# A change to a kernel

A Trainium2 kernel in raw Bass. Each change is traced through the code before it is run; then its result is given, and at the end why.

## The inputs

From the reference program:

~~~python
kernel_name = 'mk_seq_postln_d1_jaxref_r4_234f24'
~~~

The reference program's inputs, by name, type and shape:

~~~text
L0_attn_x: float32 [8, 512, 256]
L0_attn_Wq: float32 [256, 256]
L0_attn_Wk: float32 [256, 256]
L0_attn_Wv: float32 [256, 512]
L0_attn_Wg: float32 [256, 512]
L0_attn_Wo: float32 [512, 256]
L0_attn_gn_weight: float32 [128]
L0_ffn_w_gate: int32 [768, 256]
L0_ffn_w_up: int32 [768, 256]
L0_ffn_w_down: int32 [256, 768]
~~~

## The kernel

This version passes the check below. Parts that the changes do not touch are left out, as marked.

~~~python
from contextlib import ExitStack
import numpy as np
import concourse.bass as bass
from concourse import mybir
F32 = mybir.dt.float32
F32R = mybir.dt.float32r
I32 = mybir.dt.int32
ALU = mybir.AluOpType
ACT = mybir.ActivationFunctionType
P = 128
D = 256
KD = D // P
H = 4
DK = 64
DV = 128
V = H * DV
HID = 768
HB = HID // P
SEQ = 512
TS = SEQ // P
# ... lines 21 to 25 left out
FFN_LAG = 4
NATURAL = 2 * TS
def rope_tables():
    f32 = np.float32
    inv_freq = (f32(1.0) / np.power(f32(ROPE_BASE), np.arange(0, DK, 2, dtype=f32) / f32(DK))).astype(f32)
    angle = np.outer(np.arange(SEQ, dtype=f32), inv_freq).astype(f32)
    cos, sin = np.cos(angle).astype(np.float64), np.sin(angle).astype(np.float64)
    gamma = 1.0 - np.exp2(-5.0 - np.arange(H))
    steps = np.arange(SEQ) - SEQ // 2
    decay = np.stack([gamma ** steps[:, None] * DK ** -0.5, gamma ** -steps[:, None]], 1)
    full = decay[:, None, :, :, None] * np.stack([cos, sin], 1)[:, :, None, None]
    full = full.reshape(TS, P, 2, 2 * H, DK // 2).transpose(1, 0, 2, 3, 4)
    turned = (decay[:, 0, :, None, None] * np.stack([cos, sin], 1)[:, None]).reshape(2, 256, 2, 2, 2, DK // 2)
    by_row = np.empty((P, 2, 2, 2, 256))
    for a in range(2):
        for e in range(2):
            rows = slice(a * DK + e * (DK // 2), a * DK + (e + 1) * (DK // 2))
# ... lines 43 to 46 left out
def build_block(nc, xT, x, w_proj, w_o, gn, w_ffn, rope, rope_by_row, out):
    tokens = x.shape[0]
    NT = tokens // P
    NSEQ = NT // TS
    LAST = NT + DOWN_LAG + 2
    FIRST_LOOP = 3
    with ExitStack() as ctx:
# ... lines 54 to 57 left out
        def sem(name):
            return ctx.enter_context(nc.semaphore(name))
# ... lines 60 to 64 left out
        wo_hi = sb("wo_hi", [P, H, D], F32R)
        wo_lo = sb("wo_lo", [P, H, D], F32R)
        ident = sb("ident", [P, P])
        v_sb = sb("v_sb", [P, 2, V])
        state = sb("state", [P, 2, DV])
        x1T_hi = sb("x1T_hi", [P, 2, KD, 2 * P], F32R)
        x1T_lo = sb("x1T_lo", [P, 2, KD, 2 * P], F32R)
        wo_raw = sb("wo_raw", [P, H, D])
        wf_int = sb("wf_int", [P, NF], I32)
        rope_sb = sb("rope_sb", [P, TS, 2, 2 * H, DK // 2])
# ... lines 75 to 91 left out
        qk = sb("qk", [P, 2, 512])
        qkT = sb("qkT", [P, 4, P])
        attn = sb("attn", [P, H, P])
# ... lines 95 to 103 left out
        eps = sb("eps", [P, H])
        half_neg = sb("half_neg", [P, H])
# ... lines 106 to 109 left out
        ms = sb("ms", [P, 2, H])
        ms_eps = sb("ms_eps", [P, 2, H])
        rms = sb("rms", [P, 2, H])
# ... lines 113 to 130 left out
        def gate_up(w, k, kind, hb):
            at = (k * 2 + kind) * HID + hb * P
# ... lines 133 to 139 left out
        b_state = bank("b_state")
        b_ffn = [bank("b_ffn0"), bank("b_ffn1")]
        wp_in = [sem(f"wp_in{c}") for c in range(3 * KD)]
        wo_in, gn_in = sem("wo_in"), sem("gn_in")
        wf_in = [sem(f"wf_in{c}") for c in range(NFP)]
        rope_in = [sem(f"rope_in{t}") for t in range(TS)]
        rope_q_in = [sem(f"rope_q_in{r}") for r in range(2)]
        xT_in = [sem(f"xT_in{r}") for r in range(2)]
        x_in = [sem(f"x_in{r}") for r in range(2)]
        consts = sem("consts")
        wp_high, wp_split = sem("wp_high"), sem("wp_split")
        wo_scaled, wo_high, wo_split = sem("wo_scaled"), sem("wo_high"), sem("wo_split")
        filled, wf_high, wf_split = sem("filled"), sem("wf_high"), sem("wf_split")
        low_squared, wide_summed, wide_known = sem("low_squared"), sem("wide_summed"), sem("wide_known")
        xT_high, xT_split = sem("xT_high"), sem("xT_split")
        qk_done, v_done, g_done = sem("qk_done"), sem("v_done"), sem("g_done")
        rot_parts, rotated = sem("rot_parts"), sem("rotated")
        k_parts, q_cosines = sem("k_parts"), sem("q_cosines")
        q_parts, q_rotated = sem("q_parts"), sem("q_rotated")
        q_first_done, q_first_copied, q_first_turned = sem("q_first_done"), sem("q_first_copied"), sem("q_first_turned")
        qkT_done, qkT_kept = sem("qkT_done"), sem("qkT_kept")
# ... lines 161 to 167 stand in the diff
        z1_var, z1_rstd, x1_ready = sem("z1_var"), sem("z1_rstd"), sem("x1_ready")
        x1T_done, x1T_high, x1T_split = sem("x1T_done"), sem("x1T_high"), sem("x1T_split")
        x1_kept = sem("x1_kept")
        ffn_done = [sem(f"ffn_done{j}") for j in range(3)]
        silu_done = [sem(f"silu_done{j}") for j in range(3)]
        h_ready = [sem(f"h_ready{j}") for j in range(3)]
        h_high = [sem(f"h_high{j}") for j in range(3)]
        h_split = [sem(f"h_split{j}") for j in range(3)]
        down_done, z2_ready, z2_stats, z2_moments = sem("down_done"), sem("z2_ready"), sem("z2_stats"), sem("z2_moments")
        z2_var, z2_rstd, x2_ready = sem("z2_var"), sem("z2_rstd"), sem("x2_ready")
        stored = [sem(f"stored{r}") for r in range(2)]
        def half(h):
# ... lines 180 to 185 stand in the diff
            return head_bank(n, h % 2)[:, 256 + (h // 2) * DV:256 + (h // 2 + 1) * DV]
        def exists(n, lo=0):
            return not isinstance(n, int) or lo <= n < NT
        def is_slot(s, n):
            return isinstance(s, int) and s == n
        def ffn_slot(s):
            return not isinstance(s, int) or FFN_LAG <= s < NT + FFN_LAG
        def states_to(q, t):
            return 3 * q + min(t + 1, TS - 1)
        def row_bank(t, k):
            return b_rows[(5 * t + k) % 2]
        def without_down(s):
            return isinstance(s, int) and s <= DOWN_LAG
        def natural(s):
            return isinstance(s, int) and s < NATURAL
# ... lines 201 to 204 left out
        def qk_bank(s, t):
            return row_bank(t, 0 if natural(s) else 2)
        def v_bank(s, t):
            if not natural(s):
# ... lines 209 to 214 left out
        def down_bank(s, t):
            if isinstance(s, int) and s >= NT - 1:
                return b_rows[(1, 0, 1, 0, 1, 0, 1)[s - NT + 1]]
            return row_bank(t + 1, 1)
        def x1_bank(s, t):
            return b_state if isinstance(s, int) and s >= NT else b_ffn[(3 * t) % 2]
        def walk_and_drain(eng, slot, drain):
            for s in range(FIRST_LOOP * TS):
                slot(s, s // TS, s % TS, s + 2 < NT)
            with eng.Fori(FIRST_LOOP, NSEQ - 1) as q:
                for t in range(TS):
                    slot(TS * q + t, q, t, True)
            for s in range(NT - TS, NT):
                slot(s, s // TS, s % TS, s + 2 < NT)
            drain()
        def back(q, t, lag):
            d = t - lag
            return q + d // TS, d % TS
        block = ctx.enter_context(nc.Block())
        @block.sync
        def _(sp):
# ... lines 236 to 265 left out
            def slot(s, q, t):
                ring = t // 2
                pair = 2 * q + t // 2 + 2
                if natural(s) and t % 2 == 1 and not is_slot(s, 1):
                    sp.wait_ge(xT_split, s + 1)
                    load_xT(pair, ring)
                if not natural(s) and t % 2 == 0 and (not isinstance(s, int) or 2 * pair < NT):
# ... lines 273 to 275 left out
                if t % 2 == 0 and exists(m) and (not isinstance(s, int) or m + 4 < NT):
# ... lines 277 to 284 left out
            def drain():
                for s in range(NT, LAST):
                    slot(s, s // TS, s % TS)
                for r in range(2):
                    sp.wait_ge(stored[r], 16 * (NT // 2))
            walk_and_drain(sp, lambda s, q, t, ahead: slot(s, q, t), drain)
        @block.tensor
        def _(pe):
            def wait_bank(s, k, stages):
                n, banks = len(stages), 2 if len(stages) == len(row_stages) else 1
                for d in range(banks, 6 * n, banks):
                    back_slots, stage = divmod(k - d, n)
                    lag, read = stages[stage]
                    m = s + back_slots - lag
                    if exists(m):
                        pe.wait_ge(read, m + 1)
                        return
            row_stages = [(0, v_copied), (DOWN_LAG + 1, z2_ready), (0, rot_parts), (0, g_gated), (2, z1_ready)]
            first_row_stages = [row_stages[2], row_stages[1], row_stages[0], *row_stages[3:]]
            turn_stages = [(2, yT_split), (0, qkT_kept)]
            def split_product(dst, stat, mov, begun=False, more=False):
                n = len(stat)
                for i in range(n):
                    (sh, sl), (mh, ml) = stat[i], mov[i]
                    passes = [(sh, mh), (sh, ml), (sl, mh)]
                    passes = [p for p in passes if p[0] is not None and p[1] is not None]
                    for j, (a, b) in enumerate(passes):
                        mm = pe.matmul(dst, a, b, start=(i == 0 and j == 0 and not begun),
                                       stop=(i == n - 1 and j == len(passes) - 1 and not more),
                                   skip_group_check=begun or more)
                return mm
            def projection_passes(dst, stat, mov, whole):
                passes = [(sh if st == 0 else sl, mh if mt == 0 else ml)
                          for (sh, sl), (mh, ml) in zip(stat, mov) for st, mt in ((0, 0), (0, 1), (1, 0))]
                n = len(passes)
                for i in range(whole):
                    a, b = passes[i]
                    pe.matmul(dst[:], a, b, start=i == 0, stop=False, skip_group_check=True)
                for cols in (slice(0, 256), slice(256, 512)):
                    for i in range(whole, n):
                        a, b = passes[i]
                        mm = pe.matmul(dst[:, cols], a, b[:, cols], start=False, stop=i == n - 1,
                                       skip_group_check=True)
                return mm
            def turn_qk(s, q, t):
                if exists(s):
                    pe.wait_ge(rotated, s + 1)
                    wait_bank(s, 1, turn_stages)
                    for b in range(0 if natural(s) else 2, 4):
                        mm = pe.transpose(b_turn[:, b * P:(b + 1) * P], qk[:, t % 2, b * P:(b + 1) * P], ident[:])
                    mm.then_inc(qkT_done, 1)
            def project(s, q, t, c, done):
# ... lines 337 to 339 left out
                stat = [(xT_hi[:, ring, k, at:at + P], xT_lo[:, ring, k, at:at + P]) for k in range(KD)]
                mov = [(wp_hi[:, c, k, :], wp_lo[:, c, k, :]) for k in range(KD)]
                if c == (0 if natural(s) else 1):
# ... lines 343 to 345 left out
                elif without_down(s):
# ... lines 347 to 350 left out
                    elif c == 1:
                        pe.wait_ge(rot_parts, s)
                    if c == 2:
                        pe.wait_ge(v_copied, s + 1)
                elif natural(s):
# ... lines 356 to 358 left out
                dst = (qk_bank(s, t), v_bank(s, t), g_bank(s, t))[c]
                if is_slot(s, 0):
                    for k in range(KD):
                        pe.wait_ge(wp_high, KD * c + k + 1)
                        pe.matmul(dst[:], stat[k][0], mov[k][0], start=k == 0, stop=False, skip_group_check=True)
                        pe.matmul(dst[:], stat[k][1], mov[k][0], start=False, stop=False, skip_group_check=True)
                        pe.wait_ge(wp_split, KD * c + k + 1)
                        mm = pe.matmul(dst[:], stat[k][0], mov[k][1], start=False, stop=k == KD - 1,
                                       skip_group_check=True)
                elif natural(s):
                    mm = split_product(dst[:], stat, mov)
                else:
                    mm = projection_passes(dst, stat, mov, (None, 2, 3)[c])
                mm.then_inc(done, 1)
            def query_block(dst, pair, block):
                stat = [(wp_hi[:, 0, k, block * P:(block + 1) * P], wp_lo[:, 0, k, block * P:(block + 1) * P])
                        for k in range(KD)]
                mov = [(xT_hi[:, pair, k, :], xT_lo[:, pair, k, :]) for k in range(KD)]
                return split_product(dst[:, 0:256], stat, mov)
            def keys_and_queries(s, q, t):
                if not exists(s):
                    return
                ring, at = (t // 2) % 2, (t % 2) * P
                pe.wait_ge(xT_split, s + 1 if not has_q(s, t) else s + 3 if t % 2 else s + 2)
                wait_bank(s, 2, row_stages)
                dst = qk_bank(s, t)
                stat = [(xT_hi[:, ring, k, at:at + P], xT_lo[:, ring, k, at:at + P]) for k in range(KD)]
                mov = [(wp_hi[:, 0, k, 256:512], wp_lo[:, 0, k, 256:512]) for k in range(KD)]
                mm = split_product(dst[:, 256:512], stat, mov)
                if has_q(s, t):
                    mm = query_block(dst, *q_block(t))
                mm.then_inc(qk_done, 1)
                if is_slot(s, NATURAL):
                    pe.wait_ge(qkT_kept, s)
                    query_block(b_turn, 0, 0).then_inc(q_first_done, 1)
            def recall_and_score(s, q, t):
                def q_of(n, tn, h):
                    if natural(n):
                        return qkT[half(h), h // 2]
                    return qT[half(h), tn // 2, h // 2, (tn % 2) * P:(tn % 2 + 1) * P]
                n, (qn, tn) = s - 1, back(q, t, 1)
                if exists(n):
                    pe.wait_ge(qkT_kept, n + 1)
                    if is_slot(n, 2):
                        pe.wait_ge(y_ready, 1)
                    elif exists(n - 1) and not is_slot(n, 1):
                        pe.wait_ge(masked, n)
                        pe.wait_ge(y_ready, n)
                    if not natural(n):
                        pe.wait_ge(q_rotated, s - 8 if tn % 2 else s - 7)
# ... lines 409 to 419 stand in the diff
                if exists(n):
                    pe.wait_ge(x1_ready, n + 1)
                    if isinstance(s, int) and s >= NT:
                        pe.wait_ge(state_kept, 3 * NSEQ)
                        pe.wait_ge(x1T_split, n)
                    elif ffn_slot(s - 1):
                        pe.wait_ge(h_ready[1], s - FFN_LAG)
                    else:
                        pe.wait_ge(y_ready, 2)
                    dst = x1_bank(s, t)
                    for k in range(KD):
                        mm = pe.transpose(dst[:, k * P:(k + 1) * P], x1[:, tn, k * P:(k + 1) * P], ident[:])
                    mm.then_inc(x1T_done, 1)
            def retain(s, q, t):
                n, (qn, tn) = s - 1, back(q, t, 1)
                if not exists(n):
                    return
                pe.wait_ge(masked, n + 1)
                pe.wait_ge(v_copied, n + 1)
                for h in range(H):
                    mm = pe.matmul(o_of(n, h), attn[:, h, :], v_sb[:, tn % 2, h * DV:(h + 1) * DV],
                                   start=False, stop=True, skip_group_check=True)
                mm.then_inc(o_done, 1)
            def update_state(s, q, t):
                n, (qn, tn) = s - 1, back(q, t, 1)
                if exists(n) and tn < TS - 1:
                    if tn == 0 and exists(n - 2):
# ... lines 447 to 457 stand in the diff
                if exists(n):
                    pe.wait_ge(y_ready, n + 1)
                    wait_bank(s, 0, turn_stages)
                    if is_slot(s, NATURAL):
                        pe.wait_ge(q_first_copied, 1)
                    for h in range(H):
                        mm = pe.transpose(b_turn[:, h * P:(h + 1) * P], y[:, h * P:(h + 1) * P], ident[:])
                    mm.then_inc(yT_done, 1)
            def gate_up_block(s, q, t, j, wide):
                if not ffn_slot(s):
                    return
                f, ring = s - FFN_LAG, ((t - FFN_LAG) // 2) % 2
# ... lines 470 to 475 stand in the diff
                    pe.wait_ge(h_ready[j + 1], f)
                mov = [(x1T_hi[:, ring, k, :], x1T_lo[:, ring, k, :]) for k in range(KD)]
                for kind in range(2):
                    stat = [(gate_up(wf_hi, k, kind, hb), gate_up(wf_lo, k, kind, hb) if wide else None)
                            for k in range(KD)]
                    mm = split_product(dst[:, kind * 256:(kind + 1) * 256], stat, mov)
                mm.then_inc(ffn_done[j], 1)
            def attention_out(s, q, t):
                n = s - 2
                if exists(n):
                    pe.wait_ge(yT_split, n + 1)
                    if is_slot(s, 2):
                        pe.wait_ge(wo_split, 1)
                    if without_down(s):
                        pe.wait_ge(rot_parts, s + 1)
                    elif is_slot(s, NT) or is_slot(s, NT + 1):
                        pe.wait_ge(z2_ready, s - DOWN_LAG)
                    else:
                        wait_bank(s, 4, first_row_stages if natural(s) else row_stages)
                    stat = [(yT_hi[:, h * P:(h + 1) * P], yT_lo[:, h * P:(h + 1) * P]) for h in range(H)]
                    mov = [(wo_hi[:, h, :], wo_lo[:, h, :]) for h in range(H)]
                    split_product(wo_bank(s, t)[:, 0:D], stat, mov).then_inc(wo_done, 1)
            def down(s, q, t, wide, parts=(0, 1, 2), free=None):
# ... lines 499 to 507 left out
                for j in parts:
                    pe.wait_ge(h_split[j], s - FFN_LAG if t % 2 == 0 else s - FFN_LAG - 1)
                    stat = [(h_hi[:, ring, hb, at:at + P], h_lo[:, ring, hb, at:at + P]) for hb in (j, 3 + j)]
                    mov = [(down_w(wf_hi, hb), down_w(wf_lo, hb) if wide else None) for hb in (j, 3 + j)]
                    mm = split_product(down_bank(s, t)[:, 0:D], stat, mov, j > 0, j < 2)
                if 2 in parts:
                    mm.then_inc(down_done, 1)
# ... lines 515 to 518 left out
            def warm(n):
                for _ in range(n):
                    pe.matmul(b_state[:], ones[:], attn[:].rearrange("p a b -> p (a b)"), start=True, stop=True)
            def first_projection(s, q, t):
                if natural(s):
                    project(s, q, t, 0, qk_done)
                else:
                    project(s, q, t, 1, v_done)
                if is_slot(s, 1):
                    turn_qk(0, 0, 0)
            def to_projections(s, q, t, wide):
                q1, t1 = q, t - 1
                gate_up_block(s - 1, q1, t1, 1, wide)
                down(s - 1, q1, t1, wide)
                if natural(s):
                    project(s, q, t, 1, v_done)
                else:
                    keys_and_queries(s, q, t)
                if is_slot(s, 0):
                    warm(FILL)
                gate_up_block(s - 1, q1, t1, 2, wide)
                recall_and_score(s, q, t)
                update_state(s, q, t)
                turn_x1(s, q, t)
                turn_y(s, q, t)
                project(s, q, t, 2, g_done)
            def to_outputs(s, q, t):
                attention_out(s, q, t)
                retain(s, q, t)
                if is_slot(s, FFN_LAG):
                    sum_wide()
                if not is_slot(s, 0):
                    turn_qk(s, q, t)
            def slot(s, q, t, wide):
                if is_slot(s, FFN_LAG + 1):
                    gate_up_block(s - 1, q, t - 1, 0, wide)
                else:
                    first_projection(s, q, t)
                to_projections(s, q, t, wide)
                gate_up_block(s, q, t, 0, wide)
                to_outputs(s, q, t)
            def drain(wide):
                q = NSEQ
                at = lambda t: (NT + t, q, t)
                gate_up_block(*at(-1), 1, wide)
                down(*at(-1), wide, free=(z1_ready, NT - 2))
                gate_up_block(*at(-1), 2, wide)
                recall_and_score(*at(0))
                turn_x1(*at(0))
                turn_y(*at(0))
                down(*at(0), wide, (0, 1), free=(g_gated, NT))
                retain(*at(0))
                gate_up_block(*at(0), 0, wide)
                attention_out(*at(0))
                down(*at(0), wide, (2,))
                gate_up_block(*at(0), 1, wide)
                gate_up_block(*at(0), 2, wide)
                turn_y(*at(1))
                gate_up_block(*at(1), 0, wide)
                gate_up_block(*at(1), 1, wide)
                attention_out(*at(1))
                turn_x1(*at(1))
                gate_up_block(*at(1), 2, wide)
# ... lines 582 to 584 left out
                gate_up_block(*at(2), 0, wide)
                gate_up_block(*at(2), 1, wide)
                down(*at(3), wide, (0,), free=(z2_ready, NT - 4))
                gate_up_block(*at(2), 2, wide)
                down(*at(3), wide, (1,))
                for j in range(3):
                    gate_up_block(*at(3), j, wide)
# ... lines 592 to 596 left out
            def rest(wide):
                for s in range(FFN_LAG + 1, FIRST_LOOP * TS):
                    slot(s, s // TS, s % TS, wide)
                with pe.Fori(FIRST_LOOP, NSEQ - 1) as q:
                    for t in range(TS):
                        slot(TS * q + t, q, t, wide)
                for s in range(NT - TS, NT):
                    slot(s, s // TS, s % TS, wide)
# ... lines 605 to 608 left out
            for s in range(FFN_LAG + 1):
                first_projection(s, s // TS, s % TS)
                to_projections(s, s // TS, s % TS, False)
                to_outputs(s, s // TS, s % TS)
            s = FFN_LAG + 1
            first_projection(s, s // TS, s % TS)
# ... lines 615 to 621 left out
        def _(act):
# ... lines 623 to 628 left out
            def keep_qk(s, q, t):
                n = s - 1
                if exists(n):
# ... lines 632 to 634 left out
                    first = 0 if natural(n) else 2
                    act.copy(qkT[:, first:4], b_turn[:, first * P:512].rearrange("p (b n) -> p b n", n=P)).then_inc(
                        qkT_kept, 1)
            def turn_quarters(dst, src, a):
                low, high = slice(a * DK, a * DK + DK // 2), slice(a * DK + DK // 2, (a + 1) * DK)
                act.copy(dst[low], src[high, 0:256])
                return act.copy(dst[high], src[low, 0:256])
            def turn_q(s, q, t, a):
                if exists(s) and has_q(s, t):
                    if a == 0:
                        act.wait_ge(q_cosines, s - NATURAL + 1)
                        if not is_slot(s, NATURAL):
# ... lines 647 to 657 left out
            def keep_x1(s, q, t):
                n, tn = s - 4, back(q, t, 4)[1]
                if exists(n):
                    act.wait_ge(x1_ready, n + 1)
                    if is_slot(s, FFN_LAG):
# ... lines 663 to 666 left out
            def copy_v(s, q, t):
                if exists(s):
                    act.wait_ge(v_done, s + 1)
                    if exists(s - 2):
                        act.wait_ge(o_done, s - 1)
                        act.wait_ge(state_done, states_to(*back(q, t, 2)))
                    act.copy(v_sb[:, t % 2], v_bank(s, t)[:]).then_inc(v_copied, 1)
            def split_x1T(s, q, t):
                n = s - X1T_LAG
                if exists(n):
# ... lines 677 to 680 left out
                    act.copy(x1T_hi[:, ring, :, at:at + P],
                             x1_bank(s, t)[:, 0:KD * P].rearrange("p (k n) -> p k n", k=KD)).then_inc(x1T_high, 1)
            def gate_v(s, q, t):
                if exists(s):
                    act.wait_ge(g_done, s + 1)
                    if exists(s - 2):
                        act.wait_ge(y_ready, s - 1)
# ... lines 688 to 693 left out
                        act.wait_ge(wo_done, n)
                    act.copy(yT_hi[:], b_turn[:]).then_inc(yT_high, 1)
            def mean_squares(s, q, t):
                n, tn = s - 1, back(q, t, 1)[1]
                if exists(n):
                    act.wait_ge(o_done, n + 1)
                    if exists(n - 2):
                        act.wait_ge(ms_ready, n - 1)
                    for h in range(H):
                        if h > 0 or exists(n - 1):
                            act.wait_ge(squared, 4 * n + h)
                        act.activation(sq[:], o_of(n, h), ACT.Square, scale=float(DV) ** -0.5,
# ... lines 706 to 712 stand in the diff
                if not ffn_slot(s):
                    return
                u, f = (3 * t + j) % 2, s - FFN_LAG
                act.wait_ge(ffn_done[j], f + 1)
                if j == 2:
                    act.wait_ge(h_ready[0], f + 1)
                elif exists(f - 1):
                    act.wait_ge(h_ready[j + 1], f)
                act.activation(act_g[:, u], b_ffn[u][:, 0:256], ACT.Silu, scale=SCALE).then_inc(silu_done[j], 1)
            def split_h(s, t, j):
                if not ffn_slot(s):
                    return
                hb, u, f = 3 * (t % 2) + j, (3 * t + j) % 2, s - FFN_LAG
                act.wait_ge(h_ready[j], f + 1)
                if exists(f - 4):
                    act.wait_ge(down_done, f - 2 if t % 2 == 0 else f - 3)
                act.copy(h_hi[:, ((t - FFN_LAG) // 2) % 2, hb], h_full[:, u]).then_inc(h_high[j], 1)
# ... lines 730 to 744 left out
            def steady_slot(s, q, t):
# ... lines 746 to 754 left out
                if is_slot(s, NATURAL):
# ... lines 756 to 759 left out
                if is_slot(s, NATURAL):
# ... lines 761 to 768 left out
                if is_slot(s, NATURAL):
                    turn_first_q()
            def slot(s, q, t, ahead):
                if not natural(s):
# ... lines 773 to 781 left out
                if is_slot(s, FFN_LAG + 1):
                    gate(s - 1, t - 1, 0)
                keep_state(s - 1, *back(q, t, 1))
                if is_slot(s, FFN_LAG):
# ... lines 786 to 792 left out
                elif is_slot(s, FFN_LAG) or is_slot(s, FFN_LAG + 1):
                    split_xT(s + 2, *back(q, t, -2))
                    copy_v(s, q, t)
                    if is_slot(s, FFN_LAG):
# ... lines 797 to 812 left out
                if is_slot(s, FFN_LAG):
# ... lines 814 to 819 left out
                if is_slot(s, FFN_LAG):
                    sum_low_ffn(5)
                    keep_x1(s, q, t)
                if not is_slot(s, FFN_LAG):
# ... lines 824 to 862 left out
        def _(dve):
# ... lines 864 to 867 left out
            def halves(ap):
                return ap.rearrange("p (c e f) -> p c e f", e=2, f=DK // 2)
# ... lines 870 to 879 left out
            def tell_wide():
                dve.wait_ge(wide_summed, 1)
                dve.tensor_scalar(wide_rows[:], b_ffn[1][:, 0:NFP], 0.0, None, ALU.not_equal, ALU.add,
# ... lines 883 to 890 left out
            def rotate_cos(s, q, t):
                if exists(s):
                    dve.wait_ge(qk_done, s + 1)
                    if isinstance(s, int) and s < TS:
                        dve.wait_ge(rope_in[s], 16)
                    if exists(s - 1):
                        dve.wait_ge(rotated, s)
                    both = rope_sb[:, t, 0].unsqueeze(2).broadcast_to((P, 2 * H, 2, DK // 2))
# ... lines 899 to 905 left out
            def rotate(s, q, t):
                if exists(s):
# ... lines 908 to 910 left out
                    if exists(s - 2):
                        dve.wait_ge(qkT_done, s - 1)
                        dve.wait_ge(state_done, states_to(*back(q, t, 2)))
                    for e, sign in ((0, ALU.subtract), (1, ALU.add)):
                        last = dve.tensor_tensor(halves(qk[:, t % 2])[:, :, e], halves(rot_c[:])[:, :, e],
                                                 halves(rot_s[:])[:, :, e], sign)
                    last.then_inc(rotated, 1)
            def rotate_k(s, q, t):
                if exists(s):
                    dve.wait_ge(qk_done, s + 1)
                    dve.wait_ge(rotated, s)
                    if not is_slot(s, NATURAL):
                        dve.wait_ge(q_rotated, s - 7)
                    src, cos, sin = halves(qk_bank(s, t)[:, 256:512]), rope_sb[:, t, 0, H:2 * H], rope_sb[:, t, 1, H:2 * H]
                    dve.tensor_tensor(halves(rot_c[:, 256:512]), src,
                                      cos.unsqueeze(2).broadcast_to((P, H, 2, DK // 2)), ALU.mult)
# ... lines 927 to 929 left out
            def rotate_q(s, q, t):
                if exists(s) and has_q(s, t):
                    pair, block = q_block(t)
                    if is_slot(s, NATURAL) or is_slot(s, NATURAL + 1):
# ... lines 934 to 937 left out
            def sum_k(s, q, t):
                if exists(s):
                    if has_q(s, t):
                        dve.wait_ge(k_parts, s - NATURAL + 1)
# ... lines 942 to 944 left out
                    dve.wait_ge(state_done, states_to(*back(q, t, 2)))
                    for e, sign in ((0, ALU.subtract), (1, ALU.add)):
                        last = dve.tensor_tensor(halves(qk[:, t % 2, 256:512])[:, :, e],
                                                 halves(rot_c[:, 256:512])[:, :, e],
                                                 halves(rot_s[:, 256:512])[:, :, e], sign)
                    last.then_inc(rotated, 1)
            def finish_q(s, q, t):
                if not natural(s) and has_q(s, t):
# ... lines 953 to 956 left out
                    dve.wait_ge(q_parts, 1 if is_slot(s, NATURAL) else s - 6)
                    if not (isinstance(s, int) and s < NATURAL + 3):
                        dve.wait_ge(scores_done, s - 1 if t % 2 else s - 2)
                    dve.tensor_tensor(qT[:, pair, block], rot_c[:, 0:256], rot_s[:, 0:256], ALU.add).then_inc(
                        q_rotated, 1)
            def finish_first_q():
                dve.wait_ge(q_rotated, 1)
# ... lines 964 to 967 left out
                dve.tensor_tensor(qT[:, 0, 0], rot_c[:, 0:256], rot_s[:, 0:256], ALU.add).then_inc(q_rotated, 1)
            def hidden(s, t, j):
                if not ffn_slot(s):
                    return
                u, f = (3 * t + j) % 2, s - FFN_LAG
                dve.wait_ge(silu_done[j], f + 1)
                if j == 0 and ffn_slot(s) and not (isinstance(s, int) and s >= NT):
# ... lines 975 to 977 left out
                elif exists(f - 1):
                    dve.wait_ge(h_split[j + 1], f)
                dve.tensor_tensor(h_full[:, u], b_ffn[u][:, 256:512], act_g[:, u], ALU.mult).then_inc(h_ready[j], 1)
# ... lines 981 to 989 left out
            def norm_2(s, q, t):
                n, (qn, tn) = s - DOWN_LAG - 1, back(q, t, DOWN_LAG + 1)
                r = tn % 2
                if exists(n):
                    dve.wait_ge(z2_rstd, n + 1)
                    if exists(n - 2):
                        dve.wait_ge(stored[r], 16 * (2 * qn + tn // 2))
                    dve.tensor_scalar(x2[:, r, :], z2[:, r, :], mv2[:, r, 0:1], rs2[:, r, 0:1], ALU.subtract,
                                      ALU.mult).then_inc(x2_ready, 1)
            def mask(s, q, t):
                n = s - 1
                if exists(n):
# ... lines 1002 to 1009 left out
                                                 causal[:].unsqueeze(1).broadcast_to((P, 2, P)), ALU.mult)
                    last.then_inc(masked, 1)
            def split_x1T(s, q, t):
                n = s - X1T_LAG
                if exists(n):
                    ring, at = ((t - 3) // 2) % 2, ((t - 3) % 2) * P
                    dve.wait_ge(x1T_high, n + 1)
                    dve.tensor_tensor(x1T_lo[:, ring, :, at:at + P],
                                      x1_bank(s, t)[:, 0:KD * P].rearrange("p (k n) -> p k n", k=KD),
                                      x1T_hi[:, ring, :, at:at + P].bitcast(F32), ALU.subtract).then_inc(x1T_split, 1)
            def split_y(s, q, t):
                n = s - 2
# ... lines 1022 to 1027 stand in the diff
                    dve.wait_ge(rms_ready, n + 1)
                    dve.wait_ge(g_gated, n + 1)
                    if exists(n - 1):
                        dve.wait_ge(yT_done, n)
                    for h in range(H):
                        cols = slice(h * DV, (h + 1) * DV)
                        last = dve.scalar_tensor_tensor(y[:, cols], o_of(n, h), rms[:, tn % 2, h:h + 1],
                                                        g_sb[:, tn % 2, cols], ALU.mult, ALU.mult)
                    last.then_inc(y_ready, 1)
            def residual_1(s, q, t):
                n, (qn, tn) = s - 2, back(q, t, 2)
                if exists(n):
                    dve.wait_ge(wo_done, n + 1)
                    dve.wait_ge(x_in[tn // 2], 16 * (qn + 1))
                    if exists(n - 1):
                        dve.wait_ge(x1_ready, n)
                    dve.tensor_tensor(z1[:], wo_bank(s, t)[:, 0:D], x_sb[:, tn, :], ALU.add).then_inc(z1_ready, 1)
# ... lines 1045 to 1051 left out
            def residual_2(s, q, t):
                n, tn = s - DOWN_LAG, back(q, t, DOWN_LAG)[1]
                if exists(n):
# ... lines 1055 to 1058 left out
                    dve.scalar_tensor_tensor(z2[:, tn % 2], down_bank(s, t)[:, 0:D], SCALE * SCALE, x1_late[:, tn, :],
                                             ALU.mult, ALU.add).then_inc(z2_ready, 1)
# ... lines 1061 to 1068 left out
            def steady_slot(s, q, t):
                prev = (s - 1, *back(q, t, 1))
                norm_2(*prev)
                norm_1(s, q, t)
                finish_q(*prev)
                if is_slot(s, NATURAL + 1):
                    finish_first_q()
                gated_output(*prev)
                hidden(s - 1, t - 1, 1)
                residual_2(*prev)
                stats_2(*prev)
                rotate_k(s, q, t)
                rotate_q(s, q, t)
                moments_2(s - DOWN_LAG - 1, back(q, t, DOWN_LAG + 1)[1], waited=has_q(s, t))
# ... lines 1083 to 1088 stand in the diff
                hidden(s, t, 0)
                moments_1(s - 2, waited=True)
            def slot(s, q, t):
                if not natural(s):
                    steady_slot(s, q, t)
                    return
                before = (s - 1, *back(q, t, 1))
                norm_2(*before)
                norm_1(s, q, t)
                if is_slot(s, FFN_LAG + 1):
                    hidden(s - 1, t - 1, 0)
                rotate_cos(s, q, t)
                rotate_sin(s, q, t)
# ... lines 1102 to 1120 left out
                if not is_slot(s, FFN_LAG):
                    hidden(s, t, 0)
                moments_1(s - 2, waited=ffn_slot(s) and not is_slot(s, FFN_LAG))
                if is_slot(s, FFN_LAG):
# ... lines 1125 to 1178 left out
        def _(pool):
# ... lines 1180 to 1195 left out
            def split_h(s, t, j):
# ... lines 1197 to 1199 left out
                ring = ((t - FFN_LAG) // 2) % 2
                pool.wait_ge(h_high[j], s - FFN_LAG + 1)
                pool.tensor_tensor(h_lo[:, ring, hb], h_full[:, u], h_hi[:, ring, hb].bitcast(F32),
                                   ALU.subtract).then_inc(h_split[j], 1)
            def rms_norm(s, q, t):
                n, tn = s - 1, back(q, t, 1)[1]
                if exists(n):
                    pool.wait_ge(squared, 4 * n + 4)
                    if exists(n - 2):
                        pool.wait_ge(y_ready, n - 1)
                    pool.tensor_tensor(ms_eps[:, tn % 2], ms[:, tn % 2], eps[:], ALU.add).then_inc(ms_ready, 1)
                    pool.wait_ge(ms_ready, n + 1)
                    pool.tensor_tensor(rms[:, tn % 2], ms_eps[:, tn % 2], half_neg[:], ALU.pow).then_inc(rms_ready, 1)
            def inv_std(n, moments, var, rstd, mv, ve, rs):
                if exists(n):
                    pool.wait_ge(moments, n + 1)
                    pool.tensor_tensor(ve, mv[:, 1:2], eps[:, 0:1], ALU.add).then_inc(var, 1)
# ... lines 1217 to 1223 left out
            def scale_wo():
                pool.wait_ge(wo_in, 16)
                pool.wait_ge(gn_in, 16)
                flat = wo_raw[:].rearrange("p h n -> p (h n)")
                pool.tensor_tensor(flat, flat, gn_sb[:, 0:1].broadcast_to((P, H * D)), ALU.mult).then_inc(wo_scaled, 1)
            split_xT(0, 0, 0)
            split_xT(1, 0, 1)
            def steady_slot(s, q, t):
# ... lines 1232 to 1236 left out
                if is_slot(s, NATURAL):
# ... lines 1238 to 1242 left out
            def slot(s, q, t, ahead):
                if not natural(s):
# ... lines 1245 to 1283 left out
def kernel(L0_attn_x, L0_attn_Wq, L0_attn_Wk, L0_attn_Wv, L0_attn_Wg, L0_attn_Wo, L0_attn_gn_weight,
# ... lines 1285 to 1306 left out
    args = [nc.dram_tensor(n, a.shape, mybir.dt.from_np(a.dtype), kind="ExternalInput").ap()
            for n, a in arrays.items()]
    out = nc.dram_tensor("out_0", x.shape, F32, kind="ExternalOutput").ap()
# ... lines 1310 to 1312 left out
~~~

## The check

Each version is built for the chip and then run in the instruction-level simulator with its race detector on. The run must end, and the outputs must be finite and agree with the reference within bounds. A version can fail by a data race, a semaphore race, a deadlock, NaN or inf, wrong values, a read of memory that it has not written, or a refusal by the build. The simulator fills memory that was never written with NaN and refuses most reads of bytes that still belong to an earlier tile.

## Change 1, to the kernel above

~~~diff
--- before.py
+++ after.py
@@ -161,7 +161,7 @@
         v_copied, g_gated = sem("v_copied"), sem("g_gated")
         scores_done, masked = sem("scores_done"), sem("masked")
         o_done, state_done = sem("o_done"), sem("state_done")
-        state_kept = sem("state_kept")
+        state_half, state_kept = sem("state_half"), sem("state_kept")
         squared, ms_ready, rms_ready, y_ready = sem("squared"), sem("ms_ready"), sem("rms_ready"), sem("y_ready")
         yT_done, yT_high, yT_split = sem("yT_done"), sem("yT_high"), sem("yT_split")
         wo_done, z1_ready, z1_stats, z1_moments = sem("wo_done"), sem("z1_ready"), sem("z1_stats"), sem("z1_moments")
@@ -180,6 +180,8 @@
             return slice((h % 2) * DK, (h % 2 + 1) * DK)
         def head_bank(n, a):
             return b_ffn[a] if is_slot(n, 1) else b_head[a]
+        def update_bank(s, t, j):
+            return b_state[:, 0:2 * DV] if j == 0 else x1_bank(s, t)[:, 256:256 + 2 * DV]
         def scores_of(n, h):
             return head_bank(n, h % 2)[:, (h // 2) * P:(h // 2 + 1) * P]
         def o_of(n, h):
@@ -409,11 +411,22 @@
                     if tn > 0:
                         pe.wait_ge(state_kept, states_to(qn, tn - 1))
                         for h in range(H):
-                            pe.matmul(o_of(n, h), q_of(n, tn, h), state[half(h), h // 2],
-                                      start=h < 2, stop=False, skip_group_check=True)
+                            if natural(s):
+                                pe.matmul(o_of(n, h), q_of(n, tn, h), state[half(h), h // 2],
+                                          start=h < 2, stop=False, skip_group_check=True)
+                            else:
+                                for i in range(2):
+                                    pe.matmul(o_of(n, h)[half(i)], q_of(n, tn, h)[:, half(i)], state[half(h), h // 2],
+                                              start=h < 2, stop=False, skip_group_check=True)
                     for h in range(H):
-                        mm = pe.matmul(scores_of(n, h), qkT[half(h), 2 + h // 2], q_of(n, tn, h),
-                                       start=(tn == 0 and h < 2), stop=True, skip_group_check=True)
+                        if natural(s):
+                            mm = pe.matmul(scores_of(n, h), qkT[half(h), 2 + h // 2], q_of(n, tn, h),
+                                           start=(tn == 0 and h < 2), stop=True, skip_group_check=True)
+                        else:
+                            for j in range(2):
+                                mm = pe.matmul(scores_of(n, h)[half(j)], qkT[half(h), 2 + h // 2, half(j)],
+                                               q_of(n, tn, h), start=(tn == 0 and h < 2), stop=True,
+                                               skip_group_check=True)
                     mm.then_inc(scores_done, 1)
             def turn_x1(s, q, t):
                 n, tn = s - X1T_LAG, back(q, t, X1T_LAG)[1]
@@ -447,11 +460,21 @@
                         pe.wait_ge(state_kept, states_to(qn, tn) - 1)
                     pe.wait_ge(rotated, n + 1)
                     pe.wait_ge(v_copied, n + 1)
-                    for h in range(H):
-                        mm = pe.matmul(b_state[half(h), (h // 2) * DV:(h // 2 + 1) * DV],
-                                       qk[:, tn % 2, 256 + h * DK:256 + (h + 1) * DK],
-                                       v_sb[:, tn % 2, h * DV:(h + 1) * DV],
-                                       start=(tn == 0 and h < 2), stop=tn == TS - 2, skip_group_check=True)
+                    if not natural(n):
+                        pe.wait_ge(h_ready[1], s - FFN_LAG)
+                        for pr in range(2):
+                            for j in range(2):
+                                for h in (2 * pr, 2 * pr + 1):
+                                    mm = pe.matmul(update_bank(s, t, j)[half(h), pr * DV:(pr + 1) * DV],
+                                                   qk[half(j), tn % 2, 256 + h * DK:256 + (h + 1) * DK],
+                                                   v_sb[half(j), tn % 2, h * DV:(h + 1) * DV],
+                                                   start=pr == 0, stop=True, skip_group_check=True)
+                    else:
+                        for h in range(H):
+                            mm = pe.matmul(b_state[half(h), (h // 2) * DV:(h // 2 + 1) * DV],
+                                           qk[:, tn % 2, 256 + h * DK:256 + (h + 1) * DK],
+                                           v_sb[:, tn % 2, h * DV:(h + 1) * DV],
+                                           start=(tn == 0 and h < 2), stop=tn == TS - 2, skip_group_check=True)
                     mm.then_inc(state_done, 1)
             def turn_y(s, q, t):
                 n = s - 2
@@ -470,6 +493,8 @@
                 hb, dst = 3 * (t % 2) + j, b_ffn[(3 * t + j) % 2]
                 if j == 0:
                     pe.wait_ge(x1T_split, s - 3 if isinstance(s, int) and s >= NT and t % 2 else s - 2)
+                if j == 0 and not natural(s) and not (isinstance(s, int) and s in (NATURAL, NT)) and t > 0:
+                    pe.wait_ge(state_kept, states_to(q, t - 1))
                 if j == 2:
                     pe.wait_ge(h_ready[0], f + 1)
                 elif exists(f - 1):
@@ -706,7 +731,7 @@
                                        accum_out=ms[:, tn % 2, h:h + 1]).then_inc(squared, 1)
             def keep_state(s, q, t):
                 qn, tn = back(q, t, 1)
-                if exists(s - 1) and tn < TS - 1:
+                if exists(s - 1) and natural(s - 1) and tn < TS - 1:
                     act.wait_ge(state_done, states_to(qn, tn))
                     act.copy(state[:], b_state[:, 0:2 * DV].rearrange("p (c n) -> p c n", c=2)).then_inc(state_kept, 1)
             def gate(s, t, j):
@@ -1022,6 +1047,17 @@
                 if exists(n):
                     dve.wait_ge(yT_high, n + 1)
                     dve.tensor_tensor(yT_lo[:], b_turn[:], yT_hi[:].bitcast(F32), ALU.subtract).then_inc(yT_split, 1)
+            def add_state(s, q, t):
+                n, (qn, tn) = s - 1, back(q, t, 1)
+                if exists(n) and not natural(n) and tn < TS - 1:
+                    flat = state[:].rearrange("p c n -> p (c n)")
+                    dve.wait_ge(state_done, states_to(qn, tn))
+                    if tn == 0:
+                        dve.tensor_copy(flat, update_bank(s, t, 1)).then_inc(state_half, 1)
+                    else:
+                        dve.tensor_tensor(flat, update_bank(s, t, 1), flat, ALU.add).then_inc(state_half, 1)
+                    dve.wait_ge(state_half, states_to(qn, tn) - 6)
+                    dve.tensor_tensor(flat, update_bank(s, t, 0), flat, ALU.add).then_inc(state_kept, 1)
             def gated_output(s, q, t):
                 n, tn = s - 1, back(q, t, 1)[1]
                 if exists(n):
@@ -1083,6 +1119,7 @@
                 hidden(s - 1, t - 1, 2)
                 mask(s, q, t)
                 split_x1T(s, q, t)
+                add_state(s, q, t)
                 split_y(s, q, t)
                 sum_k(s, q, t)
                 residual_1(s, q, t)
~~~

### Trace

1. The diff, hunk by hunk.
 - Semaphores: adds `state_half`.
 - `update_bank`: j=0 is `b_state[:, 0:256]`, j=1 is columns 256:512 of `x1_bank(s, t)`.
 - `recall_and_score`: outside natural slots, recall and score matmuls are split into 64-wide output halves.
 - `update_state`: for non-natural n, the contraction is split into two 64-row halves in two banks, with a new wait on `h_ready[1]`.
 - `gate_up_block`: new wait on `state_kept` for j == 0.
 - `keep_state` (ACT): restricted to natural `s - 1`.
 - `add_state` (DVE): new; two operations per update, incrementing `state_half` and `state_kept`.
 - DVE `steady_slot`: calls `add_state` between `split_x1T` and `split_y`.

2. Split recall and score. Is the bit state right when the output is cut in half? `half(0)` is partitions 0:64 and `half(1)` is 64:128, so each piece covers two whole quadrants. The Trainium skill's PSUM page says that `first_mm` clears the bank over the written quadrants only. With h < 2 each head starts its own bank (`head_bank(n, h % 2)`), and both halves carry the same start flag. Heads 2 and 3 find the bits clear and overwrite. Row group follows h % 2 and so does the bank, so different row tiles do not meet in a bank. At s=8, n=7 is natural, `q_of` yields `qkT[half(h), h // 2]`, and `[:, half(i)]` slices its 128 columns. Shapes agree: 64 outputs, K=64, 128 columns.

3. Split update. With pr=0, start is true for h=0 and h=1 in each bank, on quadrants 0-1 and 2-3 respectively; pr=1 uses columns 128:256 with bits clear, so it overwrites. Row tile j=0 goes to `b_state` and j=1 to the FFN bank, so the two row tiles never share a bank. Operands start at partitions 0 or 64 on both sides. The values are two partial products, to be summed later.

4. Is the FFN bank free when the j=1 half is written? `x1_bank(s, t)` is `b_ffn[(3 * t) % 2]`. The previous writer is `gate_up_block(s - 1, t - 1, 1)`, with index (3t-2) % 2, the same bank. Its last reader is `hidden(s - 1, t - 1, 1)`, with f+1 = s-4. The new `pe.wait_ge(h_ready[1], s - FFN_LAG)` demands just s-4. For s=9 that is 5. That hidden precedes `add_state` in DVE order, so the wait is reachable.

5. Can `add_state` read that bank while `turn_x1` writes columns 0:256 of it? DVE first runs `split_x1T(s)`, which waits `x1T_high`; ACT raises that after copying the bank, following the transposes. `add_state` then comes after the transposes and the ACT read. The next bank writer is `gate_up_block(s, q, t, 0)`, index 3t % 2, and the new `state_kept` wait at `states_to(q, t - 1)` covers the DVE reads. In slot 9, q=2, t=1: 3*2+min(1,3)=7, and `add_state` for n=8 gives the seventh increment. This place closes.

6. `add_state` counts. For n=8, `states_to(2, 0)` is 7, and `state_half` must reach 7-6=1 after one increment. For n=9 it is 8-6=2; for n=12, 10-6=4. The counts track. Each operation takes one PSUM input at most, with `flat` in SBUF; the wait on `state_half` separates the same-engine read-after-write.

7. Do ACT and DVE increments of `state_kept` mix? ACT covers n=0..2 and 4..6, six in total. PE waits for 6 in slot 8 (n=7, tn=3: `states_to(1, 2)` = 3+3) before issuing the update that raises `state_done` to 7, which DVE waits for. The increments are ordered.

8. Total of `state_kept`: three per sequence, in both regimes, because `add_state` requires `exists(n)` and `tn < TS - 1`. Over NSEQ sequences the final value is 3*NSEQ. The drain branch of `turn_x1` agrees: `pe.wait_ge(state_kept, 3 * NSEQ)`.

9. What does the new `gate_up_block` wait ask for in the drain? `at = lambda t: (NT + t, q, t)` with `q = NSEQ`.
 - `at(-1)`: only j = 1 and 2, no new wait.
 - `at(0)`, j=0: s is NT and t=0, both excluded.
 - `at(1)`, j=0: printed as `gate_up_block(*at(1), 0, wide)`. Here s=NT+1. `ffn_slot` holds, since NT+1 < NT+4. `natural(s)` is false, s is not in `(NATURAL, NT)`, and t=1 > 0.
 
 The wait is therefore `state_kept` >= `states_to(NSEQ, 0)` = 3*NSEQ + min(1, 3) = 3*NSEQ+1.

10. Could another increment supply it? `add_state` at s=NT+1 would have n=NT, where `exists(n)` is false; at s=NT, tn=3 is refused. `keep_state` now demands natural `s - 1`. No other increment of `state_kept` is printed, and the existing 3*NSEQ wait names the final value. The semaphore stops one short, so PE stands at this wait. `at(2)` and `at(3)` would ask for 3*NSEQ+2 and +3.

11. Would the stop be harmless? PE still owes the FFN blocks, `turn_y(*at(1))`'s consumers and the remaining `down` calls. DVE waits for `down_done`, and sync waits for `stored[r]` at `16 * (NT // 2)`, which cannot arrive without the last tiles.

12. Weighing: steps 2 to 7 show the steady phase ordered and numerically consistent in the printed lines; some waits around the tn == 0 update are left out. The drain wait for a value above the total is met on every schedule. The forecast is a hang at PE's first FFN block of slot NT+1.

Verdict before the run: it deadlocks (chance of passing: 4 in 100).

### Result

The version deadlocked.

~~~text
DeadlockException: Deadlock detected!
simulate(): machine quiescent with 17 timeline(s) still parked — deadlock:
  core 0 I-229: parked on SemWait { wait: SyncWait { sync_type: semaphore, id: 199, ant_name: Some("x2_ready"), wait_mode: sem_ge_imm, wait_value: Some(27), wait_reg: None }, receive_overhead_ns: 0 }
  core 0 I-2775: parked on SemWait { wait: SyncWait { sync_type: semaphore, id: 159, ant_name: Some("state_kept"), wait_mode: sem_ge_imm, wait_value: Some(25), wait_reg: None }, receive_overhead_ns: 12 }
  core 0 I-6837: parked on SemWait { wait: SyncWait { sync_type: semaphore, id: 178, ant_name: Some("ffn_done0"), wait_mode: sem_ge_imm, wait_value: Some(30), wait_reg: None }, receive_overhead_ns: 4 }
  core 0 I-8141: parked on SemWait { wait: SyncWait { sync_type: semaphore, id: 181, ant_name: Some("silu_done0"), wait_mode: sem_ge_imm, wait_value: Some(30), wait_reg: None }, receive_overhead_ns: 11 }
  core 0 I-8685: parked on SemWait { wait: SyncWait { sync_type: semaphore, id: 187, ant_name: Some("h_high0"), wait_mode: sem_ge_imm, wait_value: Some(30), wait_reg: None }, receive_overhead_ns: 35 }
[cut]
~~~

## Trying a fix

Steps 9 and 10 found it: `state_kept` at 25 is `3 * NSEQ + 1` with `NSEQ` 8, and `ffn_done0` at 30 belongs to slot `NT + 1`. The exclusion `(NATURAL, NT)` must reach every drain slot, since none updates the state.

~~~diff
--- before.py
+++ after.py
@@ -494,5 +494,5 @@
                 if j == 0:
                     pe.wait_ge(x1T_split, s - 3 if isinstance(s, int) and s >= NT and t % 2 else s - 2)
-                if j == 0 and not natural(s) and not (isinstance(s, int) and s in (NATURAL, NT)) and t > 0:
+                if j == 0 and not natural(s) and not (isinstance(s, int) and (s == NATURAL or s >= NT)) and t > 0:
                     pe.wait_ge(state_kept, states_to(q, t - 1))
                 if j == 2:
~~~

Slots `NT + 1` to `NT + 3` no longer ask for 25, 26 and 27. The last `add_state` reads its bank in slot `NT - 1`, whose block 0 still waits for 24, so later writers follow on PE. Steady waits keep their counts. The risk left is an ordering fault in the drain, which the first run never reached, or a wrong value seen only at the end; both look unlikely. Chance of passing: 90 in 100.

The patched version passed the check.

The pass confirms that the drain exemption cures the hang; the patched version was not run on a chip. It gives up no overlap and no part of the change. In the forecast, "the drain, which the first run never reached" is false: that run stopped inside the drain, at `gate_up_block(*at(1), 0, wide)`, after every call of `at(0)`. Only what follows was untried. The new waits of the steady slots were not tested one by one.

## Why change 1 failed

The code's own count decides the case: a wait must not ask for more than the total of the increments. Before the change `gate_up_block` had no wait on `state_kept`, and the drain's printed ones, in `recall_and_score` at `at(0)` (`states_to(NSEQ - 1, 2)`) and in `turn_x1`, asked for exactly that total. A chip would hang too, since the same instruction streams never raise the semaphore past its total; not run there.

The trace in hindsight. The forecast was right. Step 9 decided it, with steps 8 and 10 supplying the total.

Step 12 is false in "some waits around the tn == 0 update are left out": `if tn == 0 and exists(n - 2):` is printed, and its `pe.wait_ge(state_kept, states_to(qn, tn) - 1)` opens that hunk.

Step 11's "DVE waits for `down_done`" rests on left-out lines; the message shows the wait on `silu_done0`, which the printed `hidden` makes on DVE. Step 7's six ACT increments also rest partly on unprinted calls of `keep_state`. The failing run got past the wait of `turn_x1` for 3·NSEQ, and the patched version ran to the end with that total.

To carry over. When a new semaphore wait goes into a helper that drain code also calls, evaluate its threshold for each drain call and compare it with the total number of increments; an exemption for one drain slot does not cover the others.
